# A change to a kernel

A Trainium2 kernel in raw Bass. Each change is traced through the code before it is run; then its result is given, and at the end why.

## The inputs

From the reference program:

~~~python
kernel_name = 'mk_prb_d1_jaxref_r2_6c33f7'
_drawn_inputs = setup_inputs
def setup_inputs(seed: int=0):
    np.random.seed(seed)
    _w = jnp.asarray
    def _L0_attn_setup():
        import jax, jax.numpy as jnp
        import numpy as np
        def _parallel_scan_affine(log_a, b):
            T = log_a.shape[1]
            la, bv = (log_a, b)
            stride = 1
            while stride < T:
                la_prev = jnp.roll(la, stride, axis=1).at[:, :stride, :].set(0.0)
                bv_prev = jnp.roll(bv, stride, axis=1).at[:, :stride, :].set(0.0)
                bv = jnp.exp(la) * bv_prev + bv
                la = la + la_prev
                stride *= 2
            return bv
        key = jax.random.key(seed)
        kx, kwz, kwh = jax.random.split(key, 3)
        B, T, D = (4, 2048, 512)
        x = jax.random.normal(kx, (B, T, D), dtype=jnp.float32)
        Wz = jax.random.normal(kwz, (D, D), dtype=jnp.float32) * 0.02
        bz = jnp.zeros((D,), dtype=jnp.float32)
        Wh = jax.random.normal(kwh, (D, D), dtype=jnp.float32) * 0.02
        bh = jnp.zeros((D,), dtype=jnp.float32)
        return {'x': x, 'Wz': Wz, 'bz': bz, 'Wh': Wh, 'bh': bh}
    _L0_attn_in = _L0_attn_setup()
    def _L0_ffn_setup():
        import jax, jax.numpy as jnp
        import numpy as np
        FEATURES = 512
        D_IN = 512
        def fp8_gemm_optimized(x, input_scale, kernel, kernel_scale):
            s_in = input_scale[0]
            s_k = kernel_scale[0]
            x_q = (x.astype(jnp.float32) / s_in).astype(jnp.float8_e4m3fn)
            k_q = (kernel.astype(jnp.float32) / s_k).astype(jnp.float8_e4m3fn)
            y = jnp.dot(x_q.astype(jnp.float32), k_q.astype(jnp.float32), preferred_element_type=jnp.float32)
            return y * (s_in * s_k)
        key = jax.random.key(seed)
        kx, kk, kb = jax.random.split(key, 3)
        x = jax.random.normal(kx, (4, 4096, D_IN), dtype=jnp.float32)
        limit = np.sqrt(6.0 / (D_IN + FEATURES)).astype(np.float32)
        kernel = jax.random.uniform(kk, (D_IN, FEATURES), dtype=jnp.float32, minval=-limit, maxval=limit).astype(jnp.bfloat16)
        input_scale = jnp.ones((1,), dtype=jnp.float32)
        kernel_scale = jnp.ones((1,), dtype=jnp.float32)
        bias = jnp.zeros((FEATURES,), dtype=jnp.bfloat16)
        return {'x': x, 'kernel': kernel, 'input_scale': input_scale, 'kernel_scale': kernel_scale, 'bias': bias}
    _L0_ffn_in = _L0_ffn_setup()
    _d = {'L0_attn_x': _L0_attn_in['x'], 'L0_attn_Wz': _L0_attn_in['Wz'], 'L0_attn_bz': _L0_attn_in['bz'], 'L0_attn_Wh': _L0_attn_in['Wh'], 'L0_attn_bh': _L0_attn_in['bh'], 'L0_ffn_kernel': _L0_ffn_in['kernel'], 'L0_ffn_input_scale': _L0_ffn_in['input_scale'], 'L0_ffn_kernel_scale': _L0_ffn_in['kernel_scale'], 'L0_ffn_bias': _L0_ffn_in['bias']}
    _x0 = _d['L0_attn_x']
    _d['L0_attn_x'] = jax.random.normal(jax.random.fold_in(jax.random.key(seed), 1), (4, 2048, 512), dtype=_x0.dtype)
    del _x0
    return _d
def setup_inputs(seed=0):
    import zlib
    import numpy as np
    out = dict(_drawn_inputs(seed))
    spreads = {'L0_attn_bz': (0.0, 0.8), 'L0_attn_bh': (0.0, 0.1), 'L0_ffn_bias': (0.0, 0.1)}
    factors = {}
    for name, (base, spread) in spreads.items():
        noise = np.random.default_rng([zlib.crc32(name.encode()), seed]).standard_normal(out[name].shape)
        drawn = base * np.exp(spread * noise) if base else spread * noise
        out[name] = jnp.asarray(drawn.astype(out[name].dtype))
    for name, factor in factors.items():
        out[name] = (out[name] * factor).astype(out[name].dtype)
    return out
~~~

## The kernel

This version passes the check below. Parts that the changes do not touch are left out, as marked.

~~~python
from contextlib import ExitStack
import concourse.bass as bass
from concourse import mybir
from concourse.alu_op_type import AluOpType as ALU
ACT = mybir.ActivationFunctionType
AX_X = mybir.AxisListType.X
F32, F16, BF16 = mybir.dt.float32, mybir.dt.float16, mybir.dt.bfloat16
F8, U32, I32 = mybir.dt.float8e4, mybir.dt.uint32, mybir.dt.int32
P = 128
EPS = 1e-5
A_EPS = 1e-8
XN_SCALE = 2.0 ** 10
W_TOP = 2.0 ** 14
W_LEAST = 2.0 ** -40
EXPONENT = 0x7F800000
E4M3_LEAST = 2.0 ** -6
E4M3_ROUND = 1.5 * 2.0 ** 20
E4M3_OVER = 7.33e35
SAFE_S_IN_SQUARED = 2.0 ** -6
def later(value):
    return not isinstance(value, int) or value > 0
def gated_scan_kernel(nc, x_in, wz_in, bz_in, wh_in, bh_in, kern_in, s_in_in, s_k_in, bias_in, out):
    B, SEQ, D = x_in.shape
    E = wz_in.shape[0]
    GT = 512
    TT = GT // P
    KB = D // P
    EB = E // P
    G = B * SEQ // GT
    CHUNKS = SEQ // GT
    XR = B
# ... lines 32 to 37 stand in the diff
        def ps(name, shape, dt):
            return ctx.enter_context(nc.psum_tensor(name, shape, dt))
        def sem(name):
            return ctx.enter_context(nc.semaphore(name))
        x = sb("x_ring", [P, XR, TT, D], F32)
        wnat = sb("w_natural", [P, 2, EB, D], F32)
        kern = sb("kern", [P, KB, E], BF16)
        gate_rows = sb("gate_rows", [2 * EB, P], F32)
        bias_row16 = sb("bias_row16", [EB, P], BF16)
        bias_row = sb("bias_row", [EB, P], F32)
# ... lines 48 to 53 stand in the diff
        s_product = sb("s_product", [P, 1], F32)
        s_scaled = sb("s_scaled", [P, 2], F32)
        s_inverse = sb("s_inverse", [P, 2], F32)
        row_sum = sb("row_sum", [P, 2, EB], F32)
        row_pow = sb("row_pow", [P, 2, EB], F32)
        row_low = sb("row_low", [P, 2, EB], F32)
        row_inv = sb("row_inv", [P, 2, EB], F32)
        unscale = sb("unscale", [P, 2, EB], F32)
        bh_part = sb("bh_part", [P, EB], F32)
        bh_scaled = sb("bh_scaled", [P, EB], F32)
        w_hi = sb("w_hi", [P, 2, KB, E], F16)
        w_lo = sb("w_lo", [P, 2, KB, E], F16)
        kq = sb("kq", [P, EB, KB, P], BF16)
        kv = sb("kv", [P, EB, KB, P], F32)
        km = sb("km", [P, EB, KB, P], F32)
        qv = sb("qv", [P, D], F32)
        qm = sb("qm", [P, D], F32)
        qt = sb("qt", [P, D], F32)
        qr = sb("qr", [P, D], F32)
        stats = sb("stats", [P, 4, 6], F32)
        moments = sb("moments", [P, 4, 2], F32)
# ... lines 75 to 79 left out
        n_hi = sb("n_hi", [P, 2, TT, D], F16)
        n_lo = sb("n_lo", [P, 2, TT, D], F16)
        n_q = sb("n_q", [P, 2, TT, D], BF16)
        n_bf = sb("n_bf", [P, 2, D], BF16)
        n_f8 = sb("n_f8", [P, 2, D], F8)
        x_hi = sb("x_hi", [P, 2, TT, KB, P], F16)
        x_lo = sb("x_lo", [P, 2, TT, KB, P], F16)
        x_q = sb("x_q", [P, 2, TT, KB, P], BF16)
        z = sb("z", [P, 2, GT], F32)
        one_minus_z = sb("one_minus_z", [P, 2, GT], F32)
        a = sb("a", [P, 2, GT], F32)
        b = sb("b", [P, 2, GT], F32)
        h = sb("h", [P, 2, GT], F32)
        h_last = sb("h_last", [P, B, EB], F32)
        y_bf = sb("y_bf", [P, 2, GT], BF16)
        y_biased = sb("y_biased", [P, 2, GT], BF16)
        hy = sb("hy", [P, 2, GT], F32)
        out_sb = sb("out_sb", [P, 2, TT, E], F32)
        pz = ps("pz", [P, TT, P], F32)
        ph = ps("ph", [P, 2, TT, P], F32)
        py = ps("py", [P, TT, P], F32)
        po = ps("po", [P, 2, TT, P], F32)
# ... lines 102 to 114 stand in the diff
        row_sums_ready = sem("row_sums_ready")
        w_scaled = sem("w_scaled")
        w_turned = sem("w_turned")
        w_hi_ready = sem("w_hi_ready")
        w_lo_ready = sem("w_lo_ready")
        bias_row_ready = sem("bias_row_ready")
        cols_turned = sem("cols_turned")
        cols_ready = sem("cols_ready")
        bh_ready = sem("bh_ready")
        kv_ready = sem("kv_ready")
        km_chain = sem("km_chain")
        km_ready = sem("km_ready")
        kq_chain = sem("kq_chain")
        kq_ready = sem("kq_ready")
        x_rounding = sem("x_rounding")
        sp_waited = sem("sp_waited")
        pool_waited = sem("pool_waited")
        dve_waited = sem("dve_waited")
        stats_done = sem("stats_done")
        moments_done = sem("moments_done")
        rstd_chain = sem("rstd_chain")
        shift_ready = sem("shift_ready")
        xn_ready = sem("xn_ready")
        n_bf_ready = sem("n_bf_ready")
        n_lo_ready = sem("n_lo_ready")
        n_bf_used = sem("n_bf_used")
        n_q_ready = sem("n_q_ready")
# ... lines 142 to 147 left out
        b_ready = sem("b_ready")
        h_ready = sem("h_ready")
        h_last_ready = sem("h_last_ready")
        y_ready = sem("y_ready")
        y_biased_ready = sem("y_biased_ready")
        hy_ready = sem("hy_ready")
        turned_back = sem("turned_back")
        out_ready = sem("out_ready")
        def bits(ap):
            return ap.bitcast(U32)
        def flat(ap):
            return ap.rearrange("p t c -> p (t c)")
        HEAD = 2
        ROUNDS = (G - HEAD) // B
        def all_groups(eng, group):
            for g in range(HEAD):
                group(g, g % B, g // B)
            with eng.Fori(0, ROUNDS) as c:
                for j in range(HEAD, HEAD + B):
                    group(c * B + j, j % B, c + j // B)
            for g in range(HEAD + ROUNDS * B, G):
# ... lines 169 to 174 stand in the diff
            return out[r, bass.ds(q * GT, GT), :].rearrange("(t p) d -> p t d", p=P)
        block = ctx.enter_context(nc.Block())
# ... lines 177 to 190 stand in the diff
                if later(g * EB - EB):
                    sp.wait_ge(ph_done, g * EB - EB)
                sp.sem_inc(sp_waited, 1)
                sp.dma_start_transpose(x_hi[:, i].rearrange("p t k c -> p (t k) c"), flat(n_hi[:, i])).then_inc(hi_turned[i], 16)
                sp.dma_start_transpose(x_lo[:, i].rearrange("p t k c -> p (t k) c"), flat(n_lo[:, i])).then_inc(lo_turned[i], 16)
                sp.wait_ge(n_q_ready, g * TT + TT)
                sp.sem_inc(sp_waited, 1)
                if later(g * EB - EB):
                    sp.wait_ge(py_done, g * EB - EB)
                sp.sem_inc(sp_waited, 1)
                sp.dma_start_transpose(x_q[:, i].rearrange("p t k c -> p (t k) c"), flat(n_q[:, i])).then_inc(q_turned[i], 16)
            def store(g, r, q):
# ... lines 203 to 209 stand in the diff
            def group(g, r, q):
                if later(g - 1) and there(g + 2, G):
                    sp.dma_start(x[:, (r + 2) % XR], x_rows((r + 2) % XR, q + (r + 2) // XR)).then_inc(
                        x_loaded[(r + 2) % XR], 16)
                if later(g):
                    if r:
                        store(g - 1, r - 1, q)
                    else:
                        store(g - 1, XR - 1, q - 1)
# ... lines 219 to 227 stand in the diff
            nc.gpsimd.memset(minus_half[:], -0.5).then_inc(consts_ready, 1)
            nc.gpsimd.memset(h_last[:], 0.0).then_inc(consts_ready, 1)
            pool.wait_ge(consts_ready, 3)
            nc.gpsimd.affine_select(out=ident[:], in_=ident[:], compare_op=ALU.not_equal, fill=1.0, base=0,
                                    pattern=[[-1, P]], channel_multiplier=1).then_inc(consts_ready, 1)
            def scale_of_tile(t, i):
                pool.wait_ge(moments_done, t + 1)
                if later(t - 3):
                    pool.wait_ge(xn_ready, t - 3)
                pool.sem_inc(pool_waited, 1)
                nc.gpsimd.tensor_scalar(var_eps[:, i:i + 1], moments[:, i, 1:2], XN_SCALE ** -2, EPS * XN_SCALE ** -2,
                                        ALU.mult, ALU.add).then_inc(rstd_chain, 1)
                pool.wait_ge(rstd_chain, t * 3 + 1)
                nc.gpsimd.tensor_tensor(rstd[:, i:i + 1], var_eps[:, i:i + 1], minus_half[:], ALU.pow).then_inc(rstd_chain, 1)
                pool.wait_ge(rstd_chain, t * 3 + 2)
                nc.gpsimd.tensor_tensor(mean_rstd[:, i:i + 1], moments[:, i, 0:1], rstd[:, i:i + 1],
                                        ALU.mult).then_inc(rstd_chain, 1)
                pool.wait_ge(rstd_chain, t * 3 + 3)
                pool.sem_inc(pool_waited, 1)
                nc.gpsimd.tensor_scalar(shift[:, i:i + 1], mean_rstd[:, i:i + 1], -1.0, 0.0,
                                        ALU.mult, ALU.add).then_inc(shift_ready, 1)
            def round_kernel(eb):
                pool.wait_ge(km_ready, eb + 1)
                nc.gpsimd.tensor_tensor(kv[:, eb], kv[:, eb], km[:, eb], ALU.add).then_inc(kq_chain, 1)
                pool.wait_ge(kq_chain, eb * 3 + 1)
                nc.gpsimd.tensor_tensor(kv[:, eb], kv[:, eb], km[:, eb], ALU.subtract).then_inc(kq_chain, 1)
                pool.wait_ge(kq_chain, eb * 3 + 2)
                nc.gpsimd.tensor_scalar(km[:, eb], kv[:, eb], E4M3_OVER, 0.0, ALU.mult, ALU.mult).then_inc(kq_chain, 1)
                pool.wait_ge(kq_chain, eb * 3 + 3)
# ... lines 257 to 265 stand in the diff
                    pool.wait_ge(one_minus_z_ready, s + 1)
                    if later(s - 1):
                        pool.wait_ge(h_ready, s - 1)
# ... lines 269 to 286 stand in the diff
                    act.wait_ge(n_lo_ready, t - 3)
                nc.scalar.activation(xn[:, i], x[:, xslot, i], ACT.Identity, scale=rstd[:, i:i + 1],
                                     bias=shift[:, i:i + 1]).then_inc(xn_ready, 1)
            def high_parts(t, i, slot, turns):
# ... lines 291 to 302 stand in the diff
                for w in range(2):
                    act.wait_ge(w_turned, 2 * eb + w + 1)
                    nc.scalar.activation(w_hi[:, w, :, eb * P:(eb + 1) * P], pw[:, w], ACT.Copy).then_inc(w_hi_ready, 1)
            def scale_kernel(eb):
# ... lines 307 to 335 stand in the diff
                    else:
# ... lines 337 to 357 stand in the diff
                    nc.scalar.activation(y_bf[:, eb % 2], flat(py[:]), ACT.Copy, scale=s_product[:]).then_inc(y_ready, 1)
            all_groups(act, group)
        @block.vector
        def _(dve):
            v = nc.vector
            count = [0]
            def chain(ins):
                count[0] += 1
                ins.then_inc(setup, 1)
                dve.wait_ge(setup, count[0])
            def tile_stats(t, i, xslot):
                v.bn_stats(stats[:, i], x[:, xslot, i]).then_inc(stats_done, 1)
            def tile_moments(t, i):
                dve.wait_ge(stats_done, t + 1)
                if later(t - 3):
                    dve.wait_ge(shift_ready, t - 3)
                dve.sem_inc(dve_waited, 1)
                v.bn_aggr(moments[:, i], stats[:, i]).then_inc(moments_done, 1)
            def scale_w(eb):
                dve.wait_ge(row_sums_ready, 2 * eb + 2)
                chain(v.tensor_scalar(bits(row_pow[:, :, eb]), bits(row_sum[:, :, eb]), EXPONENT, None, ALU.bitwise_and))
                chain(v.tensor_scalar(row_low[:, :, eb], row_pow[:, :, eb], W_LEAST, None, ALU.max))
                chain(v.reciprocal(row_inv[:, :, eb], row_low[:, :, eb]))
                for w in range(2):
                    v.tensor_scalar(wnat[:, w, eb], wnat[:, w, eb], row_inv[:, w, eb:eb + 1], W_TOP,
                                    ALU.mult, ALU.mult).then_inc(w_scaled, 1)
                v.tensor_scalar(unscale[:, :, eb], row_low[:, :, eb], 1.0 / (W_TOP * XN_SCALE), None, ALU.mult)
            def split_w_lo(eb):
                for w in range(2):
                    cut = slice(eb * P, (eb + 1) * P)
                    dve.wait_ge(w_hi_ready, 2 * eb + w + 1)
                    v.tensor_tensor(w_lo[:, w, :, cut], pw[:, w], w_hi[:, w, :, cut], ALU.subtract).then_inc(w_lo_ready, 1)
# ... lines 390 to 392 left out
                v.tensor_scalar(bh_scaled[:, eb:eb + 1], bh_part[:, eb:eb + 1], W_TOP * XN_SCALE, None,
                                ALU.mult).then_inc(bh_ready, 1)
            def kernel_power(eb):
                dve.wait_ge(kv_ready, eb + 1)
                v.tensor_scalar(bits(km[:, eb]), bits(kv[:, eb]), EXPONENT, None, ALU.bitwise_and).then_inc(km_chain, 1)
                dve.wait_ge(km_chain, eb + 1)
                v.tensor_scalar(km[:, eb], km[:, eb], E4M3_LEAST, E4M3_ROUND, ALU.max, ALU.mult).then_inc(km_ready, 1)
            ROUNDING = 6
            def round_e4m3(dst, src, inverse, base):
                v.tensor_scalar(qv[:], src, inverse, None, ALU.mult).then_inc(x_rounding, 1)
                dve.wait_ge(x_rounding, base + 1)
                v.tensor_scalar(bits(qm[:]), bits(qv[:]), EXPONENT, None, ALU.bitwise_and).then_inc(x_rounding, 1)
                dve.wait_ge(x_rounding, base + 2)
                v.tensor_scalar(qt[:], qm[:], E4M3_LEAST, E4M3_ROUND, ALU.max, ALU.mult).then_inc(x_rounding, 1)
                dve.wait_ge(x_rounding, base + 3)
                v.tensor_tensor(qr[:], qv[:], qt[:], ALU.add).then_inc(x_rounding, 1)
                dve.wait_ge(x_rounding, base + 4)
                v.tensor_tensor(qm[:], qr[:], qt[:], ALU.subtract).then_inc(x_rounding, 1)
                dve.wait_ge(x_rounding, base + 5)
                v.tensor_scalar(qv[:], qm[:], E4M3_OVER, 0.0, ALU.mult, ALU.mult).then_inc(x_rounding, 1)
# ... lines 413 to 447 stand in the diff
            v.reciprocal(s_inverse[:], s_scaled[:])
# ... lines 449 to 472 stand in the diff
                    dve.wait_ge(stored[r % 2], (q * 2 + r // 2) * 16)
                cut = slice(eb * P, (eb + 1) * P)
                v.tensor_tensor(out_sb[:, r % 2, :, cut], x[:, r, :, cut], po[:, eb % 2], ALU.add).then_inc(out_ready, 1)
# ... lines 476 to 483 stand in the diff
                    dve.wait_ge(z_ready, s + 1)
                    if not later(g):
# ... lines 486 to 496 stand in the diff
                        elif r:
                            add_x(s - 1, EB - 1, r - 1, q)
                        else:
                            add_x(s - 1, EB - 1, B - 1, q - 1)
                    dve.wait_ge(a_ready, s + 1)
                    dve.wait_ge(b_ready, s + 1)
                    if later(s - 3):
# ... lines 504 to 510 stand in the diff
                                    ALU.add).then_inc(y_biased_ready, 1)
                    dve.wait_ge(h_ready, s + 1)
                    dve.wait_ge(y_biased_ready, s + 1)
                    if later(s - 1):
                        dve.wait_ge(turned_back, s - 1)
# ... lines 516 to 528 stand in the diff
        @block.tensor
        def _(pe):
            def turn_w(eb):
                for w in range(2):
                    pe.wait_ge(w_scaled, 2 * eb + w + 1)
                    if eb:
                        pe.wait_ge(w_lo_ready, 2 * eb + w - 1)
                    for kb in range(KB):
                        last = pe.transpose(pw[:, w, kb], wnat[:, w, eb, kb * P:(kb + 1) * P], ident[:])
                    last.then_inc(w_turned, 1)
            def project(dst, w, eb, slot, turns):
                cut = slice(eb * P, (eb + 1) * P)
                if turns is not None:
                    pe.wait_ge(hi_turned[slot], turns * 16)
                for kb in range(KB):
                    pe.matmul(dst, w_hi[:, w, kb, cut], x_hi[:, slot, :, kb], start=(kb == 0), stop=False)
# ... lines 545 to 550 stand in the diff
            def turn_back(s, eb):
                pe.wait_ge(hy_ready, s + 1)
                if later(s - 1):
                    pe.wait_ge(out_ready, s - 1)
                for t in range(TT):
# ... lines 556 to 567 stand in the diff
                    s = g * EB + eb
                    turns = 2 * q + r // 2 + 1 if eb == 0 else None
# ... lines 570 to 579 stand in the diff
                    if later(s):
                        turn_back(s - 1, (eb - 1) % 4)
                        pe.wait_ge(y_ready, s)
                    else:
                        pe.wait_ge(cols_ready, 1)
                    if not later(g):
                        pe.wait_ge(kq_ready, eb + 1)
                    if eb == 0:
                        pe.wait_ge(q_turned[slot], turns * 16)
                    for kb in range(KB):
                        last = pe.matmul(py[:], kq[:, eb, kb], x_q[:, slot, :, kb], start=(kb == 0), stop=(kb == KB - 1))
                    last.then_inc(py_done, 1)
            all_groups(pe, group)
            turn_back(STEPS - 1, EB - 1)
_INS = ['L0_attn_x', 'L0_attn_Wz', 'L0_attn_bz', 'L0_attn_Wh', 'L0_attn_bh', 'L0_ffn_kernel',
        'L0_ffn_input_scale', 'L0_ffn_kernel_scale', 'L0_ffn_bias']
def kernel(**inputs):
    import numpy as _np
    import concourse.bacc as _bacc
    from concourse import mybir as _mybir
# ... lines 600 to 611 left out
~~~

## The check

Each version is built for the chip and then run in the instruction-level simulator with its race detector on. The run must end, and the outputs must be finite and agree with the reference within bounds. A version can fail by a data race, a semaphore race, a deadlock, NaN or inf, wrong values, a read of memory that it has not written, or a refusal by the build. The simulator fills memory that was never written with NaN and refuses most reads of bytes that still belong to an earlier tile.

## Change 1, to the kernel above

~~~diff
--- before.py
+++ after.py
@@ -32,6 +32,8 @@
     TILES, STEPS = TT * G, EB * G
     assert B == 4 and TT == 4 and KB == 4 and EB == 4 and G == 16 and CHUNKS == 4
     STATS_AHEAD, SPLIT_AHEAD = 7, 6
+    FIRST_STATS = [[TT + 1, TT + 2], [TT + 3, TT + 4], [TT + 5], [TT + 6]]
+    FIRST_SPLIT = [[TT, TT + 1], [TT + 2, TT + 3], [TT + 4], [TT + 5]]
     with ExitStack() as ctx:
         def sb(name, shape, dt):
             return ctx.enter_context(nc.sbuf_tensor(name, shape, dt))
@@ -48,6 +50,7 @@
         scales = sb("scales", [P, 2], F32)
         ident = sb("ident", [P, P], F32)
         minus_half = sb("minus_half", [P, 1], F32)
+        unused = sb("unused", [P, 1], F32)
         cols = sb("cols", [P, 3 * EB], F32)
         s_square = sb("s_square", [P, 1], F32)
         is_safe = sb("is_safe", [P, 1], I32)
@@ -102,13 +105,17 @@
         pw = ps("pw", [P, 2, KB, P], F32)
         x_loaded = [sem(f"x_loaded{i}") for i in range(XR)]
         x0_loaded = [sem(f"x0_loaded{i}") for i in range(TT)]
-        w_loaded = [[sem(f"w{w}_first"), sem(f"w{w}_rest")] for w in range(2)]
+        w_loaded = [[sem(f"w{w}_loaded{i}") for i in range(3)] for w in range(2)]
         kern_loaded = sem("kern_loaded")
-        small_loaded = sem("small_loaded")
+        scales_loaded = sem("scales_loaded")
+        rows_loaded = sem("rows_loaded")
         hi_turned = [sem(f"hi_turned{i}") for i in range(2)]
         lo_turned = [sem(f"lo_turned{i}") for i in range(2)]
         q_turned = [sem(f"q_turned{i}") for i in range(2)]
+        first_hi_turned = sem("first_hi_turned")
+        first_lo_turned = sem("first_lo_turned")
         stored = [sem(f"stored{i}") for i in range(2)]
+        last_stored = [sem(f"last_stored{i}") for i in range(EB)]
         consts_ready = sem("consts_ready")
         setup = sem("setup")
         scales_ready = sem("scales_ready")
@@ -169,6 +176,13 @@
                 group(g, g % B, g // B)
         def there(n, end):
             return not isinstance(n, int) or n < end
+        def tiles_at(g, r, q, eb, ahead, first):
+            if not later(g):
+                return [(t, t % TT, t // TT % B, t // TT // B) for t in first[eb]]
+            if not there(g * EB + eb + ahead, TILES):
+                return []
+            after = (eb + ahead) // TT
+            return [(g * EB + eb + ahead, (eb + ahead) % TT, (r + after) % B, q + (r + after) // B)]
         def x_rows(r, q):
             return x_in[r, bass.ds(q * GT, GT), :].rearrange("(t p) d -> p t d", p=P)
         def out_rows(r, q):
@@ -177,14 +191,22 @@
         @block.sync
         def _(sp):
             w_dram = [w.rearrange("(b p) d -> p b d", p=P) for w in (wz_in, wh_in)]
-            for t in range(TT):
+            def load_x0(t):
                 sp.dma_start(x[:, 0, t], x_in[0, t * P:(t + 1) * P, :]).then_inc(x0_loaded[t], 16)
-            for w in range(2):
-                sp.dma_start(wnat[:, w, 0:1], w_dram[w][:, 0:1]).then_inc(w_loaded[w][0], 16)
+            def load_w(part, blocks):
+                for w in range(2):
+                    sp.dma_start(wnat[:, w, blocks], w_dram[w][:, blocks]).then_inc(w_loaded[w][part], 16)
+            for t in range(TT - 1):
+                load_x0(t)
+            load_w(0, slice(0, 1))
+            load_x0(TT - 1)
             sp.dma_start(kern[:], kern_in.rearrange("(k p) e -> p k e", p=P)).then_inc(kern_loaded, 16)
+            load_w(1, slice(1, 2))
+            sp.dma_start(gate_rows[0:EB], bz_in.rearrange("(b p) -> b p", p=P)).then_inc(rows_loaded, 16)
+            sp.dma_start(gate_rows[EB:2 * EB], bh_in.rearrange("(b p) -> b p", p=P)).then_inc(rows_loaded, 16)
+            sp.dma_start(bias_row16[:], bias_in.rearrange("(b p) -> b p", p=P)).then_inc(rows_loaded, 16)
             sp.dma_start(x[:, 1], x_rows(1, 0)).then_inc(x_loaded[1], 16)
-            for w in range(2):
-                sp.dma_start(wnat[:, w, 1:EB], w_dram[w][:, 1:EB]).then_inc(w_loaded[w][1], 16)
+            load_w(2, slice(2, EB))
             def turn_group(g, i):
                 sp.wait_ge(n_lo_ready, g * TT + TT)
                 sp.sem_inc(sp_waited, 1)
@@ -203,7 +225,17 @@
                 sp.wait_ge(out_ready, g * EB + EB)
                 sp.sem_inc(sp_waited, 1)
                 sp.dma_start(out_rows(r, q), out_sb[:, r % 2]).then_inc(stored[r % 2], 16)
-            turn_group(0, 0)
+            pair = TT // 2
+            sp.wait_ge(n_bf_ready, pair)
+            sp.dma_start_transpose(x_hi[:, 0, 0:pair].rearrange("p t k c -> p (t k) c"), flat(n_hi[:, 0, 0:pair])).then_inc(first_hi_turned, 16)
+            sp.wait_ge(n_lo_ready, pair)
+            sp.dma_start_transpose(x_lo[:, 0, 0:pair].rearrange("p t k c -> p (t k) c"), flat(n_lo[:, 0, 0:pair])).then_inc(first_lo_turned, 16)
+            sp.wait_ge(n_bf_ready, TT)
+            sp.dma_start_transpose(x_hi[:, 0, pair:TT].rearrange("p t k c -> p (t k) c"), flat(n_hi[:, 0, pair:TT])).then_inc(hi_turned[0], 16)
+            sp.wait_ge(n_lo_ready, TT)
+            sp.dma_start_transpose(x_lo[:, 0, pair:TT].rearrange("p t k c -> p (t k) c"), flat(n_lo[:, 0, pair:TT])).then_inc(lo_turned[0], 16)
+            sp.wait_ge(n_q_ready, TT)
+            sp.dma_start_transpose(x_q[:, 0].rearrange("p t k c -> p (t k) c"), flat(n_q[:, 0])).then_inc(q_turned[0], 16)
             for r in range(2, XR):
                 sp.dma_start(x[:, r], x_rows(r, 0)).then_inc(x_loaded[r], 16)
             turn_group(1, 1)
@@ -219,9 +251,16 @@
                     if there(g + 1, G):
                         turn_group(g + 1, (r + 1) % 2)
             all_groups(sp, group)
-            store(G - 1, (G - 1) % B, (G - 1) // B)
-            for i in range(2):
-                sp.wait_ge(stored[i], 16 * (G // 2))
+            last = G - 1
+            for eb in range(EB):
+                cut = slice(eb * P, (eb + 1) * P)
+                sp.wait_ge(out_ready, last * EB + eb + 1)
+                sp.dma_start(out_rows(last % B, last // B)[:, :, cut], out_sb[:, last % 2, :, cut]).then_inc(
+                    last_stored[eb], 16)
+            sp.wait_ge(stored[0], 16 * (G // 2))
+            sp.wait_ge(stored[1], 16 * (G // 2 - 1))
+            for eb in range(EB):
+                sp.wait_ge(last_stored[eb], 16)
         @block.gpsimd
         def _(pool):
             nc.gpsimd.memset(ident[:], 0.0).then_inc(consts_ready, 1)
@@ -257,9 +296,8 @@
                 nc.gpsimd.tensor_tensor(kq[:, eb], kv[:, eb], km[:, eb], ALU.add).then_inc(kq_ready, 1)
             for t in range(TT):
                 scale_of_tile(t, t)
+            scale_of_tile(TT, 0)
             round_kernel(0)
-            for t in range(TT, STATS_AHEAD):
-                scale_of_tile(t, t % 4)
             def group(g, r, q):
                 for eb in range(EB):
                     s = g * EB + eb
@@ -269,18 +307,17 @@
                     pool.sem_inc(pool_waited, 1)
                     nc.gpsimd.tensor_scalar(a[:, eb % 2], one_minus_z[:, eb % 2], 1.0, A_EPS,
                                             ALU.mult, ALU.add).then_inc(a_ready, 1)
-                    if there(s + STATS_AHEAD, TILES):
-                        scale_of_tile(s + STATS_AHEAD, (eb + STATS_AHEAD) % 4)
+                    for t, i, _, _ in tiles_at(g, r, q, eb, STATS_AHEAD, FIRST_STATS):
+                        scale_of_tile(t, i)
                     if not later(g) and eb + 1 < EB:
                         round_kernel(eb + 1)
             all_groups(pool, group)
         @block.scalar
         def _(act):
-            act.dma_start(scales[:, 0:1], s_in_in.rearrange("(a b) -> a b", a=1).to_broadcast([P, 1])).then_inc(small_loaded, 16)
-            act.dma_start(scales[:, 1:2], s_k_in.rearrange("(a b) -> a b", a=1).to_broadcast([P, 1])).then_inc(small_loaded, 16)
-            act.dma_start(gate_rows[0:EB], bz_in.rearrange("(b p) -> b p", p=P)).then_inc(small_loaded, 16)
-            act.dma_start(gate_rows[EB:2 * EB], bh_in.rearrange("(b p) -> b p", p=P)).then_inc(small_loaded, 16)
-            act.dma_start(bias_row16[:], bias_in.rearrange("(b p) -> b p", p=P)).then_inc(small_loaded, 16)
+            act.dma_start(scales[:, 0:1], s_in_in.rearrange("(a b) -> a b", a=1).to_broadcast([P, 1])).then_inc(scales_loaded, 16)
+            act.dma_start(scales[:, 1:2], s_k_in.rearrange("(a b) -> a b", a=1).to_broadcast([P, 1])).then_inc(scales_loaded, 16)
+            act.wait_ge(consts_ready, 3)
+            nc.scalar.activation(unused[:], minus_half[:], ACT.Sigmoid)
             def normalise(t, i, xslot):
                 act.wait_ge(shift_ready, t + 1)
                 if later(t - 3):
@@ -291,12 +328,17 @@
                 act.wait_ge(xn_ready, t + 1)
                 if i == 0 and later(turns):
                     act.wait_ge(hi_turned[slot], turns * 16)
+                    if slot == 0 and not later(turns - 1):
+                        act.wait_ge(first_hi_turned, 16)
                 nc.scalar.activation(n_hi[:, slot, i], xn[:, i], ACT.Copy)
                 if later(t - 1):
                     act.wait_ge(n_bf_used, t - 1)
                 nc.scalar.activation(n_bf[:, i % 2], xn[:, i], ACT.Copy).then_inc(n_bf_ready, 1)
-            def sum_rows(w, eb):
-                act.wait_ge(w_loaded[w][min(eb, 1)], 16)
+            def sum_rows(eb):
+                for w in range(2):
+                    sum_row_block(w, eb)
+            def sum_row_block(w, eb):
+                act.wait_ge(w_loaded[w][min(eb, 2)], 16)
                 nc.scalar.activation(out_sb[:, w, eb], wnat[:, w, eb], ACT.Abs,
                                      accum_out=row_sum[:, w, eb:eb + 1]).then_inc(row_sums_ready, 1)
             def split_w(eb):
@@ -307,29 +349,27 @@
                 nc.scalar.activation(kv[:, eb], kern[:, :, eb * P:(eb + 1) * P], ACT.Copy,
                                      scale=s_inverse[:, 1:2]).then_inc(kv_ready, 1)
             normalise(0, 0, 0)
+            high_parts(0, 0, 0, 0)
             normalise(1, 1, 0)
-            high_parts(0, 0, 0, 0)
+            sum_rows(0)
+            high_parts(1, 1, 0, 0)
             normalise(2, 2, 0)
-            high_parts(1, 1, 0, 0)
+            high_parts(2, 2, 0, 0)
             normalise(3, 3, 0)
-            high_parts(2, 2, 0, 0)
-            sum_rows(0, 0)
-            sum_rows(1, 0)
+            split_w(0)
             high_parts(3, 3, 0, 0)
             act.wait_ge(scales_ready, 1)
             act.wait_ge(kern_loaded, 16)
             scale_kernel(0)
-            split_w(0)
-            for eb in range(1, EB):
-                for w in range(2):
-                    sum_rows(w, eb)
-            scale_kernel(1)
-            for t in range(TT, SPLIT_AHEAD):
-                normalise(t, t % 4, 1)
-                high_parts(t, t % 4, 1, 0)
+            sum_rows(1)
             def group(g, r, q):
                 for eb in range(EB):
                     s = g * EB + eb
+                    tiles = tiles_at(g, r, q, eb, SPLIT_AHEAD, FIRST_SPLIT)
+                    if len(tiles) == 2:
+                        (t, i, tr, tq), tiles = tiles[0], tiles[1:]
+                        normalise(t, i, tr)
+                        high_parts(t, i, tr % 2, 2 * tq + tr // 2)
                     act.wait_ge(pz_done, s + 1)
                     if later(s - 1):
                         act.wait_ge(b_ready, s - 1)
@@ -337,21 +377,21 @@
                         act.wait_ge(cols_ready, 1)
                     nc.scalar.activation(z[:, eb % 2], flat(pz[:]), ACT.Sigmoid, scale=unscale[:, 0, eb:eb + 1],
                                          bias=cols[:, eb:eb + 1]).then_inc(z_ready, 1)
-                    if not later(g) and eb + 1 < EB:
-                        split_w(eb + 1)
-                    t = s + SPLIT_AHEAD
-                    i, ahead = (eb + SPLIT_AHEAD) % 4, (eb + SPLIT_AHEAD) // 4
-                    if there(t, TILES):
-                        normalise(t, i, (r + ahead) % XR)
+                    for t, i, tr, tq in tiles:
+                        normalise(t, i, tr)
                     act.wait_ge(z_ready, s + 1)
                     if later(s - 1):
                         act.wait_ge(a_ready, s - 1)
                     nc.scalar.activation(one_minus_z[:, eb % 2], z[:, eb % 2], ACT.Identity, scale=-1.0,
                                          bias=1.0).then_inc(one_minus_z_ready, 1)
-                    if there(t, TILES):
-                        high_parts(t, i, (r + ahead) % 2, 2 * q + (r + ahead) // 2)
-                    if not later(g) and eb + 2 < EB:
-                        scale_kernel(eb + 2)
+                    if not later(g) and eb + 1 < EB:
+                        split_w(eb + 1)
+                    for t, i, tr, tq in tiles:
+                        high_parts(t, i, tr % 2, 2 * tq + tr // 2)
+                    if not later(g) and eb + 1 < EB:
+                        scale_kernel(eb + 1)
+                        if eb + 2 < EB:
+                            sum_rows(eb + 2)
                     act.wait_ge(py_done, s + 1)
                     if later(s - 1):
                         act.wait_ge(y_biased_ready, s - 1)
@@ -413,35 +453,39 @@
                 dve.wait_ge(x_rounding, base + 6)
                 return v.tensor_tensor(dst, qm[:], qv[:], ALU.add)
             def low_part(t, i, slot, turns):
-                dve.wait_ge(n_bf_ready, t + 1)
                 if i == 0 and later(turns):
                     dve.wait_ge(lo_turned[slot], turns * 16)
+                    if slot == 0 and not later(turns - 1):
+                        dve.wait_ge(first_lo_turned, 16)
                 v.tensor_tensor(n_lo[:, slot, i], xn[:, i], n_hi[:, slot, i], ALU.subtract).then_inc(n_lo_ready, 1)
-            def quantise(t, i, slot, turns, safe):
+            def prepare(t, i, slot, turns):
                 with dve.If(safe == 1):
+                    dve.wait_ge(n_bf_ready, t + 1)
                     if later(t - 1):
                         dve.wait_ge(n_q_ready, t - 1)
-                        dve.sem_inc(dve_waited, 1)
+                    dve.sem_inc(dve_waited, 1)
                     v.tensor_scalar(n_f8[:, i % 2], n_bf[:, i % 2], s_inverse[:, 0:1], None, ALU.mult,
                                     saturate=False).then_inc(n_bf_used, 1)
+                    low_part(t, i, slot, turns)
                     dve.wait_ge(n_bf_used, t + 1)
                     if i == 0 and later(turns):
                         dve.wait_ge(q_turned[slot], turns * 16)
                     dve.sem_inc(dve_waited, 1)
                     v.tensor_copy(n_q[:, slot, i], n_f8[:, i % 2]).then_inc(n_q_ready, 1)
                 with dve.Else():
+                    dve.wait_ge(n_bf_ready, t + 1)
+                    low_part(t, i, slot, turns)
                     if i == 0 and later(turns):
                         dve.wait_ge(q_turned[slot], turns * 16)
                     last = round_e4m3(n_q[:, slot, i], n_bf[:, i % 2], s_inverse[:, 0:1], t * ROUNDING)
                     last.then_inc(n_bf_used, 1)
                     dve.wait_ge(n_bf_used, t + 1)
                     dve.sem_inc(n_q_ready, 1)
-            for t in range(TT):
+            for t in range(2):
                 dve.wait_ge(x0_loaded[t], 16)
                 tile_stats(t, t, 0)
                 tile_moments(t, t)
-            dve.wait_ge(small_loaded, 5 * 16)
-            v.tensor_copy(bias_row[:], bias_row16[:]).then_inc(bias_row_ready, 1)
+            dve.wait_ge(scales_loaded, 2 * 16)
             v.tensor_scalar(s_scaled[:, 0:1], scales[:, 0:1], XN_SCALE, None, ALU.mult)
             v.tensor_tensor(s_square[:], scales[:, 0:1], scales[:, 0:1], ALU.mult)
             chain(v.tensor_copy(s_scaled[:, 1:2], scales[:, 1:2]))
@@ -449,24 +493,27 @@
             v.tensor_tensor(s_product[:], scales[:, 0:1], scales[:, 1:2], ALU.mult).then_inc(scales_ready, 1)
             chain(v.tensor_scalar(is_safe[:], s_square[:], SAFE_S_IN_SQUARED, None, ALU.is_ge))
             safe = v.value_load(is_safe[0:1, 0:1], min_val=0, max_val=1)
-            for t in range(TT):
-                low_part(t, t, 0, 0)
-                quantise(t, t, 0, 0, safe)
+            for t in range(2, TT):
+                dve.wait_ge(x0_loaded[t], 16)
+                tile_stats(t, t, 0)
+                tile_moments(t, t)
+            prepare(0, 0, 0, 0)
             scale_w(0)
-            kernel_power(0)
+            prepare(1, 1, 0, 0)
+            dve.wait_ge(rows_loaded, 3 * 16)
+            v.tensor_copy(bias_row[:], bias_row16[:]).then_inc(bias_row_ready, 1)
+            prepare(2, 2, 0, 0)
+            split_w_lo(0)
             dve.wait_ge(cols_turned, 1)
             v.tensor_copy(cols[:], flat(py[:])[:, 0:3 * EB]).then_inc(cols_ready, 1)
-            split_w_lo(0)
+            dve.wait_ge(x_loaded[1], 16)
+            tile_stats(TT, 0, 1)
+            tile_moments(TT, 0)
+            prepare(3, 3, 0, 0)
+            kernel_power(0)
             dve.wait_ge(cols_ready, 1)
             scale_bh(0)
             scale_w(1)
-            dve.wait_ge(x_loaded[1], 16)
-            for t in range(TT, STATS_AHEAD):
-                tile_stats(t, t % 4, 1)
-                tile_moments(t, t % 4)
-            for t in range(TT, SPLIT_AHEAD):
-                low_part(t, t % 4, 1, 0)
-                quantise(t, t % 4, 1, 0, safe)
             def add_x(s, eb, r, q):
                 dve.wait_ge(turned_back, s + 1)
                 if eb == 0 and later(q * 2 + r // 2):
@@ -476,8 +523,16 @@
             def group(g, r, q):
                 for eb in range(EB):
                     s = g * EB + eb
+                    to_measure = tiles_at(g, r, q, eb, STATS_AHEAD, FIRST_STATS)
+                    to_split = tiles_at(g, r, q, eb, SPLIT_AHEAD, FIRST_SPLIT)
+                    if len(to_split) == 2:
+                        (t, i, tr, tq), to_split = to_split[0], to_split[1:]
+                        prepare(t, i, tr % 2, 2 * tq + tr // 2)
+                    if len(to_measure) == 2:
+                        (t, i, tr, tq), to_measure = to_measure[0], to_measure[1:]
+                        tile_stats(t, i, tr)
+                        tile_moments(t, i)
                     if not later(g) and eb + 1 < EB:
-                        kernel_power(eb + 1)
                         split_w_lo(eb + 1)
                         scale_bh(eb + 1)
                     dve.wait_ge(ph_done, s + 1)
@@ -486,11 +541,10 @@
                         dve.wait_ge(bh_ready, eb + 1)
                     v.scalar_tensor_tensor(b[:, eb % 2], flat(ph[:, eb % 2]), bh_scaled[:, eb:eb + 1], z[:, eb % 2],
                                            ALU.add, ALU.mult).then_inc(b_ready, 1)
-                    t, i, ahead = s + STATS_AHEAD, (eb + STATS_AHEAD) % 4, (eb + STATS_AHEAD) // 4
-                    if there(t, TILES):
+                    for t, i, tr, tq in to_measure:
                         if i == 0:
-                            dve.wait_ge(x_loaded[(r + ahead) % XR], (q + (r + ahead) // XR + 1 - FIRST[(r + ahead) % XR]) * 16)
-                        tile_stats(t, i, (r + ahead) % XR)
+                            dve.wait_ge(x_loaded[tr], (tq + 1 - FIRST[tr]) * 16)
+                        tile_stats(t, i, tr)
                     if later(s):
                         if eb:
                             add_x(s - 1, eb - 1, r, q)
@@ -504,7 +558,7 @@
                         dve.wait_ge(h_last_ready, s - 3)
                     v.tensor_tensor_scan(h[:, eb % 2], a[:, eb % 2], b[:, eb % 2], h_last[:, r, eb:eb + 1],
                                          ALU.mult, ALU.add).then_inc(h_ready, 1)
-                    if there(t, TILES):
+                    for t, i, tr, tq in to_measure:
                         tile_moments(t, i)
                     dve.wait_ge(y_ready, s + 1)
                     v.tensor_scalar(y_biased[:, eb % 2], y_bf[:, eb % 2], cols[:, 2 * EB + eb:2 * EB + eb + 1], None,
@@ -516,13 +570,12 @@
                     v.scalar_tensor_tensor(hy[:, eb % 2], h[:, eb % 2], unscale[:, 1, eb:eb + 1],
                                            y_biased[:, eb % 2], ALU.mult, ALU.add).then_inc(hy_ready, 1)
                     v.tensor_copy(h_last[:, r, eb:eb + 1], h[:, eb % 2, GT - 1:GT]).then_inc(h_last_ready, 1)
-                    if not later(g) and eb + 2 < EB:
-                        scale_w(eb + 2)
-                    t, i, ahead = s + SPLIT_AHEAD, (eb + SPLIT_AHEAD) % 4, (eb + SPLIT_AHEAD) // 4
-                    if there(t, TILES):
-                        slot, turns = (r + ahead) % 2, 2 * q + (r + ahead) // 2
-                        low_part(t, i, slot, turns)
-                        quantise(t, i, slot, turns, safe)
+                    if not later(g) and eb + 1 < EB:
+                        if eb + 2 < EB:
+                            scale_w(eb + 2)
+                        kernel_power(eb + 1)
+                    for t, i, tr, tq in to_split:
+                        prepare(t, i, tr % 2, 2 * tq + tr // 2)
             FIRST = [1] + [0] * (XR - 1)
             all_groups(dve, group)
             add_x(STEPS - 1, EB - 1, (G - 1) % B, (G - 1) // B)
@@ -545,6 +598,8 @@
                     pe.matmul(dst, w_lo[:, w, kb, cut], x_hi[:, slot, :, kb], start=False, stop=False)
                 if turns is not None:
                     pe.wait_ge(lo_turned[slot], turns * 16)
+                    if slot == 0 and not later(turns - 1):
+                        pe.wait_ge(first_lo_turned, 16)
                 for kb in range(KB):
                     last = pe.matmul(dst, w_hi[:, w, kb, cut], x_lo[:, slot, :, kb], start=False, stop=(kb == KB - 1))
                 return last
@@ -556,12 +611,12 @@
                     last = pe.transpose(po[:, eb % 2, t], hy[:, eb % 2, t * P:(t + 1) * P], ident[:])
                 last.then_inc(turned_back, 1)
             pe.wait_ge(consts_ready, 4)
-            pe.wait_ge(small_loaded, 5 * 16)
+            turn_w(0)
+            pe.wait_ge(rows_loaded, 3 * 16)
             small = flat(py[:])
             pe.transpose(small[:, 0:2 * EB], gate_rows[:], ident[0:2 * EB, 0:2 * EB])
             pe.wait_ge(bias_row_ready, 1)
             pe.transpose(small[:, 2 * EB:3 * EB], bias_row[:], ident[0:EB, 0:EB]).then_inc(cols_turned, 1)
-            turn_w(0)
             def group(g, r, q):
                 slot = r % 2
                 for eb in range(EB):
@@ -570,10 +625,14 @@
                     if later(s):
                         pe.wait_ge(z_ready, s)
                     if not later(g):
-                        pe.wait_ge(w_lo_ready, 2 * eb + 2)
+                        pe.wait_ge(w_lo_ready, 2 * eb + 1)
+                        if eb == 0:
+                            pe.wait_ge(first_hi_turned, 16)
                     project(pz[:], 0, eb, slot, turns).then_inc(pz_done, 1)
                     if not later(g) and eb + 1 < EB:
                         turn_w(eb + 1)
+                    if not later(g):
+                        pe.wait_ge(w_lo_ready, 2 * eb + 2)
                     if later(s - 1):
                         pe.wait_ge(b_ready, s - 1)
                     project(ph[:, eb % 2], 1, eb, slot, None).then_inc(ph_done, 1)
~~~

### Trace

1. The hunks in order.
   - Tables `FIRST_STATS` and `FIRST_SPLIT`; new SBUF tile `unused`.
   - Semaphores: `w_loaded` gets 3 per weight, `small_loaded` splits into `scales_loaded` and `rows_loaded`, and `first_hi_turned`, `first_lo_turned`, `last_stored[4]` are new.
   - `tiles_at` picks the tiles to measure or split at each step.
   - SP: load order; group 0's high and low parts transposed in two halves; last store cut into four.
   - Pool: the setup covers tiles 0 to 4; the loop takes its tiles from `FIRST_STATS`.
   - ACT: two DMAs, an early Sigmoid, a new setup order; `sum_rows(eb + 2)` and `scale_kernel(eb + 1)` move into the loop, with scratch in `out_sb`.
   - DVE: `prepare` joins `low_part` and the quantising; setup and loop are reordered.
   - PE: `turn_w(0)` goes first; the `w_lo_ready` wait is split; waits for the first halves are added.

2. Tables by hand. For g = 0, `later(0)` is false, so `tiles_at` returns the tables. Statistics: step 0 gives 5, 6; step 1 gives 7, 8; step 2 gives 9; step 3 gives 10. Splits: step 0 gives 4, 5; step 1 gives 6, 7; step 2 gives 8; step 3 gives 9. At g = 1, eb = 0 the formula gives 4+7 = 11 and 4+6 = 10, so each sequence continues without a gap. At s = 63, `there` is false for 69 and 70. A middle step, g = 6, eb = 2, r = 2, q = 1: split tile is 32, i = 0, after = 2, row 0, q 2. That is group 8, and turns = 4 matches the four earlier even groups.

3. Loads. DVE now waits `scales_loaded` 32 before reading `scales`, and `rows_loaded` 48 before copying `bias_row16`. PE waits 48 before reading `gate_rows`. Since 48 is the total of three DMAs, only full completion meets it. Weight block 0 uses part 0, block 1 part 1, blocks 2 and 3 part 2, as `min(eb, 2)` selects. The Sigmoid reads `minus_half` after `consts_ready` 3, which counts the three memsets. Those reads are covered.

4. Group 0's halves. `n_bf_ready` 2 follows the writes of `n_hi` tiles 0 and 1 in ACT's FIFO queue; `n_lo_ready` 2 counts the low tiles themselves. PE waits `first_hi_turned` before `project`, then `hi_turned[0]` 16; for the low half it waits inside `project`, `lo_turned[0]` 16 and then `first_lo_turned`. At group 2 the overwrite of `n_hi[:, 0]` waits `hi_turned[0]` 16 and also `first_hi_turned`, because turns = 1. Both halves are covered.

5. Setup progress. ACT runs normalise and high parts of tiles 0 to 3, `sum_rows(0)`, `split_w(0)`, `scale_kernel(0)`, `sum_rows(1)`. `high_parts(2)` needs `n_bf_used` 1 from `prepare(0)`; `prepare(0)` needs `n_bf_ready` 1, already given. `split_w(0)` needs `w_turned`, which needs `scale_w(0)`, which needs `row_sums_ready` 2; `sum_rows(0)` comes earlier. `prepare(3)` needs `high_parts(3)`, which needs `n_bf_used` 2. Pool's `scale_of_tile(4)` needs `moments_done` 5, issued by DVE before `kernel_power(0)`, and `xn_ready` 1. So the setup finishes with `shift_ready` at exactly 5.

6. ACT at s = 0. The list is tiles 4 and 5. The first is taken off: `normalise(4)` waits `shift_ready` 5, which setup supplies. `act.wait_ge(pz_done, 1)` then passes once PE has the transposes, and `z` is issued. Next comes `for t, i, tr, tq in tiles: normalise(t, i, tr)` with t = 5. Its first line is `act.wait_ge(shift_ready, t + 1)`, that is 6. The activation that increments `one_minus_z_ready` is written after it.

7. Who supplies the sixth `shift_ready`? Only `scale_of_tile(5)`. In setup Pool does `scale_of_tile(t, t)` for 0 to 3, then `scale_of_tile(TT, 0)`, tile 4; the removed loop `for t in range(TT, STATS_AHEAD)` used to cover 5 and 6. Tile 5 is now in `FIRST_STATS[0]`, reached in Pool's group loop at s = 0. There Pool first meets `pool.wait_ge(one_minus_z_ready, s + 1)`, that is 1, then computes `a`, and only then runs `scale_of_tile(5, 1)`.

8. Could anything break the circle? `one_minus_z_ready` 1 comes only from ACT's `one_minus_z`, behind the wait for 6. `shift_ready` 6 comes only from Pool, behind the wait for 1. Each engine has its own instruction stream, so neither wait can be passed by a later instruction of its own engine. DVE does supply `moments_done` 6: `tile_moments(5)` stands at the top of step 0 and needs `shift_ready` 2. That does not help, as Pool is stuck before reading it. Nor does `tile_moments(6)`, after the scan, which itself needs `a_ready` 1.

9. Does the same shape recur? At s = 1, ACT needs `shift_ready` 8 for tile 7 before `one_minus_z`, while Pool holds 5 and 6 after its step 0 and makes 7 and 8 only after `a(1)`: the same circle again. In the steady state, step s splits tile s + 6, measured at step s − 1, so no circle closes there; only the doubled first steps close it.

10. `out_sb` as scratch. `sum_rows(3)` would run on ACT at s = 1, writing `out_sb[:, w, 3]`. DVE's `add_x(0, ...)` at s = 1 writes `out_sb[:, 0, :, 0:128]`, overlapping in row block 3. DVE before that waits `w_hi_ready` 6, `ph_done` 2 and `turned_back` 1, none of which follows `sum_rows(3)`; `scale_w(3)` waits `row_sums_ready` 8 only later. ACT waits on nothing from `add_x`. That is an unordered pair of writes, but it lies in step 1, beyond the point where step 0 stops.

11. PE's split wait: `pz` needs `w_lo_ready` 1 for w = 0, `ph` needs 2; `turn_w(1)` writes each half of `pw` after `w_lo_ready` 1 and 2. The last store waits `out_ready` 61 to 64 per cut, with 8 and 7 stores on `stored`. These hold.

12. Weighing. The circle of steps 6 to 8 is certain on every schedule and is met in the first step of group 0. The write race of step 10 is real in the code but comes after it, so ACT and Pool are expected to wait on each other for ever.

Verdict before the run: it deadlocks (chance of passing: 3 in 100).

### Result

The version deadlocked.

~~~text
DeadlockException: Deadlock detected!
simulate(): machine quiescent with 33 timeline(s) still parked — deadlock:
  core 0 I-1100: parked on SemWait { wait: SyncWait { sync_type: semaphore, id: 155, ant_name: Some("shift_ready"), wait_mode: sem_ge_imm, wait_value: Some(6), wait_reg: None }, receive_overhead_ns: 4 }
  core 0 I-1953: parked on SemWait { wait: SyncWait { sync_type: semaphore, id: 137, ant_name: Some("w_hi_ready"), wait_mode: sem_ge_imm, wait_value: Some(3), wait_reg: None }, receive_overhead_ns: 7 }
  core 0 I-351: parked on SemWait { wait: SyncWait { sync_type: semaphore, id: 165, ant_name: Some("one_minus_z_ready"), wait_mode: sem_ge_imm, wait_value: Some(1), wait_reg: None }, receive_overhead_ns: 8 }
  core 0 I-4001: parked on SemWait { wait: SyncWait { sync_type: semaphore, id: 138, ant_name: Some("w_lo_ready"), wait_mode: sem_ge_imm, wait_value: Some(3), wait_reg: None }, receive_overhead_ns: 29 }
[cut]
~~~

## Trying a fix

Steps 6 to 8 found it: ACT is parked on `shift_ready` 6, Pool on `one_minus_z_ready` 1; the cut message's `w_hi_ready` 3 and `w_lo_ready` 3 follow. Pool must make each pair's first scale before that wait. Step 10's write race also needs an order, `row_sums_ready` 8 before `add_x`.

~~~diff
--- before.py
+++ after.py
@@ -302,4 +302,8 @@
                 for eb in range(EB):
                     s = g * EB + eb
+                    tiles = tiles_at(g, r, q, eb, STATS_AHEAD, FIRST_STATS)
+                    if len(tiles) == 2:
+                        (t, i, _, _), tiles = tiles[0], tiles[1:]
+                        scale_of_tile(t, i)
                     pool.wait_ge(one_minus_z_ready, s + 1)
                     if later(s - 1):
@@ -308,5 +312,5 @@
                     nc.gpsimd.tensor_scalar(a[:, eb % 2], one_minus_z[:, eb % 2], 1.0, A_EPS,
                                             ALU.mult, ALU.add).then_inc(a_ready, 1)
-                    for t, i, _, _ in tiles_at(g, r, q, eb, STATS_AHEAD, FIRST_STATS):
+                    for t, i, _, _ in tiles:
                         scale_of_tile(t, i)
                     if not later(g) and eb + 1 < EB:
@@ -548,4 +552,6 @@
                     if later(s):
                         if eb:
+                            if not later(g):
+                                dve.wait_ge(row_sums_ready, 2 * EB)
                             add_x(s - 1, eb - 1, r, q)
                         elif r:
~~~

Tiles 5 and 7 need `moments_done` 6 and 8, which DVE issues at the top of steps 0 and 1, so Pool can supply `shift_ready` 6 and 8 before its waits. The `rstd_chain` order stays the same. DVE's new wait for 8 meets `sum_rows(3)`, which ACT reaches in step 1 without `add_x(0)`, so no new circle closes. The remaining risk is a second hidden race in the reordered setup or in a left-out line. Chance of passing: 85 in 100.

The patched version passed the check.

The run confirms both orders together, not on a chip; no run tested the `row_sums_ready` wait alone. The patch cures the circle and gives up the overlap of `add_x(0, ...)` with `sum_rows(3)`. At eb = 2 and 3 that wait is already met. "Pool must make each pair's first scale before that wait" is too strong: `normalise(5)` could follow `one_minus_z` on ACT instead. "Step 10's write race also needs an order" is too strong as well: with a separate scratch tile in `sum_row_block` the two writes would share no bytes and would need no order. The first variant was not run.

## Why change 1 failed

Neither engine can pass its own wait: what an engine needs before it gives an increment cannot be made behind a wait for that increment. The Trainium skill's architecture page gives each engine its own instruction stream, synchronised only by semaphores, so a chip would hang too (not run). Before the change, Pool's setup loop `for t in range(TT, STATS_AHEAD)` scaled tiles 4, 5 and 6 before any group.

The trace in hindsight. The forecast was right. Steps 6 to 8 decided it, and they hold. Recounted: `shift_ready` 5 after setup; tile 32 with turns 4 at g = 6, eb = 2; `out_ready` 61 to 64; 8 and 7 stores.

The recurrence in step 9 holds as well: the patched version scales tile 7 early by the same lines that serve tile 5.

The `out_sb` race of step 10 stands in the code, but the failing run stopped before it, so no run shows it. The patched version orders it: DVE waits for all eight row sums before `add_x(0, ...)`, and ACT reaches `sum_rows(3)` without needing that call. Steps 5 and 10 pass over `scale_bh`, whose first lines are left out; steps 6 to 8, which decide, rest on printed lines alone.

To carry over. When setup work is moved into the first trips of a pipelined loop on several engines, list for each engine which tiles it needs before it gives the increment that the producer waits on, and check that the producer makes that tile before its own wait on the consumer. Recount this for each trip that handles two tiles, since the single-tile steady state can hide the circle.
